# A change to a kernel

A Trainium2 kernel in raw Bass. Each change is traced through the code before it is run; then its result is given, and at the end why.

## The inputs

From the reference program:

~~~python
kernel_name = 'mk_xattn_ffn_d1_seqx_r8_b2b9db'
~~~

The reference program's inputs, by name, type and shape:

~~~text
x: float32 [8, 128, 512]
ctx_4096: float32 [8, 128, 512]
mask_BxSxS2_ff0: float32 [8, 128, 128]
L0_xattn_wq: float32 [512, 4096]
L0_xattn_wk: float32 [512, 1024]
L0_xattn_wv: float32 [512, 1024]
L0_xattn_wo: float32 [4096, 512]
L0_ffn_gate_w: int32 [512, 1792]
L0_ffn_gate_z: int32 [4, 1792]
L0_ffn_gate_s: float32 [4, 1792]
L0_ffn_up_w: int32 [512, 1792]
L0_ffn_up_z: int32 [4, 1792]
L0_ffn_up_s: float32 [4, 1792]
L0_ffn_down_w: int32 [1792, 512]
L0_ffn_down_z: int32 [14, 512]
L0_ffn_down_s: float32 [14, 512]
~~~

## The kernel

This version passes the check below. Parts that the changes do not touch are left out, as marked.

~~~python
from contextlib import ExitStack
import numpy as np
import concourse.bass as bass
from concourse import mybir
F32 = mybir.dt.float32
F32R = mybir.dt.float32r
I32 = mybir.dt.int32
ALU = mybir.AluOpType
ACT = mybir.ActivationFunctionType
RMAX = bass.bass_isa.ReduceOp.max
P = 128
B = 8
SEQ = 128
DM = 512
KT = DM // P
DK = 128
GROUPS = 8
HPG = 4
HB = B // 2
TOK = HB * SEQ
TILES = GROUPS * B
FF = 1792
FT = FF // (2 * P)
NW = 6
EPS = 1e-5
ROPE_BASE = 10000.0
SCALE = float(DK) ** -0.5
CHUNKS = 6
POS_K, POS_V = 0, 4
HEAD_OF = {1: 0, 2: 1, 3: 2, 5: 3}
ROPE_ORDER = {0: 0, 1: 1, 2: 2, 3: 3, 5: 4}
CHUNKS_AT = ((0, 1), (2,), (3, 4), (5,))
CONVERT_AT = {1: (0, 1), 2: (2,), 3: (3, 4), 4: (5,)}
def wait_pos(e, sem, value):
    if isinstance(value, int) and value <= 0:
        return
    e.wait_ge(sem, value)
def build(nc, x, ctx, mask, wq, wk, wv, wo, gate_w, gate_z, gate_s, up_w, up_z, up_s,
          down_w, down_z, down_s, cos_in, sin_in, out):
    with ExitStack() as top:
        def sb(stack, name, shape, dt=F32):
            return stack.enter_context(nc.sbuf_tensor(name, shape, dt))
        def sem(name):
            return top.enter_context(nc.semaphore(name))
# ... lines 45 to 47 left out
        Qf = sb(top, "Qf", [P, 2, HB, HPG, SEQ])
# ... lines 49 to 60 left out
        with ExitStack() as a:
# ... lines 62 to 69 left out
            Q_hi = sb(a, "Q_hi", [P, 2, HPG * SEQ], F32R)
            Q_lo = sb(a, "Q_lo", [P, 2, HPG * SEQ], F32R)
            K_hi = sb(a, "K_hi", [P, 2, HB, SEQ], F32R)
            K_lo = sb(a, "K_lo", [P, 2, HB, SEQ], F32R)
            V_hi = sb(a, "V_hi", [P, 2, HB, DK], F32R)
            V_lo = sb(a, "V_lo", [P, 2, HB, DK], F32R)
            maskT = sb(a, "maskT", [P, B, SEQ])
            kvf = sb(a, "kvf", [P, TOK])
            rot = sb(a, "rot", [P, TOK])
            sc = sb(a, "sc", [P, 2, HPG * SEQ])
            smax = sb(a, "smax", [P, HPG * SEQ])
            P_hi = sb(a, "P_hi", [P, 2, HPG * SEQ], F32R)
            P_lo = sb(a, "P_lo", [P, 2, HPG * SEQ], F32R)
            seed = sb(a, "seed", [P, HPG * SEQ])
            nrec = sb(a, "nrec", [P, HPG * SEQ])
            On = sb(a, "On", [P, HPG * SEQ])
            O_hi = sb(a, "O_hi", [P, HPG * SEQ], F32R)
            O_lo = sb(a, "O_lo", [P, HPG * SEQ], F32R)
        mask_raw = (seed, nrec)
        with ExitStack() as f:
            F_w = sb(f, "F_w", [P, NW, DM])
            F_z = sb(f, "F_z", [P, NW, DM], I32)
# ... lines 92 to 98 left out
        ps = top.enter_context(nc.psum_tensor("ps", [P, 8, 512], F32))
        BANK_PROJ, BANK_SC, BANK_PV, BANK_SUM, BANK_OP, BANK_VT = 0, 2, 4, 5, 6, 7
        JOB_BANKS = (2, 3, 4, 5)
        BANK_GATE, BANK_UP, BANK_DOWN = 0, 2, 4
# ... lines 103 to 108 left out
        s_job, s_job_hi, s_job_lo = sem("s_job"), sem("s_job_hi"), sem("s_job_lo")
        s_raw = [sem("s_raw0"), sem("s_raw1")]
        s_whi, s_wlo = sem("s_whi"), sem("s_wlo")
        s_wo_raw, s_wo_hi, s_wo_lo = sem("s_wo_raw"), sem("s_wo_hi"), sem("s_wo_lo")
        s_proj, s_rot, s_roped = sem("s_proj"), sem("s_rot"), sem("s_roped")
        s_rope_cos, s_rope_sin = sem("s_rope_cos"), sem("s_rope_sin")
        s_khi, s_klo = sem("s_khi"), sem("s_klo")
        s_vcopy, s_vt, s_vhi, s_vlo = sem("s_vcopy"), sem("s_vt"), sem("s_vhi"), sem("s_vlo")
        s_qhi, s_qlo = sem("s_qhi"), sem("s_qlo")
        s_scores, s_masked, s_max_go = sem("s_scores"), sem("s_masked"), sem("s_max_go")
        s_max, s_shift = sem("s_max"), sem("s_shift")
        s_exp, s_phi, s_plo = sem("s_exp"), sem("s_phi"), sem("s_plo")
        s_sum, s_pv, s_ln, s_seed = sem("s_sum"), sem("s_pv"), sem("s_ln"), sem("s_seed")
        s_newton, s_on, s_ohi, s_olo = sem("s_newton"), sem("s_on"), sem("s_ohi"), sem("s_olo")
        s_op, s_acc = sem("s_op"), sem("s_acc")
        s_fin = [sem(f"s_fin{m}") for m in range(NW)]
        s_fsub, s_fmul, s_fhi, s_flo = sem("s_fsub"), sem("s_fmul"), sem("s_fhi"), sem("s_flo")
        s_gu, s_silu, s_h, s_hhi, s_hlo = sem("s_gu"), sem("s_silu"), sem("s_h"), sem("s_hhi"), sem("s_hlo")
        s_down, s_facc, s_out = sem("s_down"), sem("s_facc"), sem("s_out")
        JOBS = [("c", b) for b in range(HB)] + [("x", b) for b in range(HB)] + [("m", 0)]
        FIRST_JOBS = len(JOBS)
        JOBS += [("c", b) for b in range(HB, B)] + [("x", b) for b in range(HB, B)] + [("m", 1)]
        ATT_JOBS = len(JOBS)
        JOBS += [("y", b) for b in range(B)]
        def lo_jobs(n):
            return sum(what != "m" for what, _ in JOBS[:n])
        STAGED = [n for n, (what, _) in enumerate(JOBS) if what != "m"]
        def stage_of(n):
            return stage[:, STAGED.index(n) % 4, :]
        def staged_before(n):
            k = STAGED.index(n) - 4
            return STAGED[k] if k >= 0 else None
        def normalised_before(n):
            return sum(what in "xy" for what, _ in JOBS[:n])
# ... lines 143 to 149 left out
        sin_b = sinT[:, :].unsqueeze(1).broadcast_to([P, HB, SEQ])
        def by_batch(ap):
            return ap.rearrange("p (b q) -> p b q", b=HB)
        def read_chunk_wait(e, c_unit, pos):
            if pos == POS_V:
                wait_pos(e, s_vcopy, c_unit + 1)
            else:
                wait_pos(e, s_rope_cos, 5 * c_unit + ROPE_ORDER[pos] + 1)
        block = top.enter_context(nc.Block())
        @block.sync
        def _(sp):
            def load_piece(group, pos):
                wait_pos(sp, s_wlo, CHUNKS * group + pos - 1)
                if pos == POS_K:
                    src = wk_v[:, :, bass.ds(group * DK, DK)]
                elif pos == POS_V:
                    src = wv_v[:, :, bass.ds(group * DK, DK)]
                else:
                    src = wq_v[:, :, bass.ds((group * HPG + HEAD_OF[pos]) * DK, DK)]
                sp.dma_start(W_raw[:, pos % 2], src).then_inc(s_raw[pos % 2], 16)
            def load_wo(group):
                wait_pos(sp, s_wo_lo, HPG * group)
                sp.dma_start(wo_raw[:, :, :], wo_v[:, bass.ds(group * HPG, HPG), :]).then_inc(s_wo_raw, 16)
            for b in range(HB):
                sp.dma_start(stage[:, b, :], ctx[b]).then_inc(s_c[b], 16)
# ... lines 175 to 223 left out
        def _(pool):
            nc.gpsimd.memset(ones_f[:, :], 1.0).then_inc(s_ones_f, 1)
            nc.gpsimd.memset(ident[:, :], 0.0).then_inc(s_ident, 1)
            pool.wait_ge(s_ident, 1)
            nc.gpsimd.affine_select(out=ident[:, :], in_=ident[:, :], compare_op=ALU.not_equal, fill=1.0,
                                    base=0, pattern=[[-1, P]], channel_multiplier=1).then_inc(s_ident, 1)
            def split_piece(group, pos):
                pool.wait_ge(s_whi, group * CHUNKS + pos + 1)
                nc.gpsimd.tensor_tensor(W_lo[:, pos], W_raw[:, pos % 2], W_hi[:, pos].bitcast(F32),
                                        ALU.subtract).then_inc(s_wlo, 1)
            def tile(g, k, last=False):
                s = g * B + k
                pool.wait_ge(s_masked, s + 1)
                wait_pos(pool, s_shift, s)
                pool.sem_inc(s_max_go, 1)
                nc.gpsimd.partition_all_reduce(smax[:, :], sc[:, k % 2, :], P, RMAX).then_inc(s_max, 1)
                pool.wait_ge(s_max, s + 1)
                nc.gpsimd.tensor_tensor(sc[:, k % 2, :], sc[:, k % 2, :], smax[:, :],
                                        ALU.subtract).then_inc(s_shift, 1)
                if not last:
                    for pos in CONVERT_AT.get(k, ()):
                        split_piece(g + 1, pos)
            for pos in range(CHUNKS):
                split_piece(0, pos)
            with pool.Fori(0, GROUPS - 1) as g:
                for k in range(B):
                    tile(g, k)
            for k in range(B):
                tile(GROUPS - 1, k, last=True)
            def scale_piece(t, m):
                pool.wait_ge(s_fsub, t * NW + m + 1)
                nc.gpsimd.tensor_tensor(F_w[:, m, :], F_w[:, m, :], F_s[:, m, :], ALU.mult).then_inc(s_fmul, 1)
            for m in (0, 1):
                scale_piece(0, m)
            with pool.Fori(0, FT - 1) as t:
                for m in (2, 3, 4, 5):
                    scale_piece(t, m)
                for m in (0, 1):
                    scale_piece(t + 1, m)
            for m in (2, 3, 4, 5):
                scale_piece(FT - 1, m)
        @block.scalar
        def _(act):
            def job(n):
                what, b = JOBS[n]
                bank = ps[:, JOB_BANKS[n % 4], :]
                act.wait_ge(s_job, n + 1)
                if what == "m":
                    nc.scalar.copy(maskT[:, b * HB:(b + 1) * HB, :], by_batch(bank)).then_inc(s_job_hi, 1)
                else:
                    dst = cT_hi if what == "c" else xT_hi
                    nc.scalar.copy(dst[:, :, b * SEQ:(b + 1) * SEQ], by_batch(bank)).then_inc(s_job_hi, 1)
            def whi(group, pos):
                act.wait_ge(s_raw[pos % 2], (group * 3 + pos // 2 + 1) * 16)
                wait_pos(act, s_proj, CHUNKS * (2 * group - 1) + pos + 1)
                nc.scalar.copy(W_hi[:, pos], W_raw[:, pos % 2]).then_inc(s_whi, 1)
            def wo_hi_part(group, h):
                act.wait_ge(s_wo_raw, group * 16 + 16)
                wait_pos(act, s_op, group * B)
                nc.scalar.copy(wo_hi[:, h, :], wo_raw[:, h, :]).then_inc(s_wo_hi, 1)
            def swap_halves(unit, pos):
                r = unit * 5 + ROPE_ORDER[pos]
                act.wait_ge(s_proj, unit * CHUNKS + pos + 1)
                wait_pos(act, s_roped, r)
                bank, H = ps[:, BANK_PROJ + pos % 2, :], DK // 2
                nc.scalar.copy(rot[0:H, :], bank[H:DK, :])
                nc.scalar.copy(rot[H:DK, :], bank[0:H, :]).then_inc(s_rot, 1)
            def khi(unit, buf):
                act.wait_ge(s_roped, unit * 5 + 1)
                wait_pos(act, s_scores, unit * HB - HB)
                nc.scalar.copy(K_hi[:, buf].rearrange("p b q -> p (b q)"), kvf[:, :]).then_inc(s_khi, 1)
            def vcopy(unit):
                act.wait_ge(s_proj, unit * CHUNKS + POS_V + 1)
                act.wait_ge(s_klo, unit + 1)
                nc.scalar.copy(kvf[:, :], ps[:, BANK_PROJ + POS_V % 2, :]).then_inc(s_vcopy, 1)
            def vhi(unit, buf):
                act.wait_ge(s_vt, unit + 1)
                wait_pos(act, s_pv, unit * HB - HB)
                nc.scalar.copy(V_hi[:, buf], by_batch(ps[:, BANK_VT, :])).then_inc(s_vhi, 1)
            def qhi(s, unit, k):
                act.wait_ge(s_roped, unit * 5 + 5)
                wait_pos(act, s_scores, s - 1)
                nc.scalar.copy(Q_hi[:, k % 2, :],
                               Qf[:, (k // HB) % 2, k % HB].rearrange("p h q -> p (h q)")).then_inc(s_qhi, 1)
            def ohi(s):
                act.wait_ge(s_on, s + 1)
                wait_pos(act, s_op, s)
                nc.scalar.copy(O_hi[:, :], On[:, :]).then_inc(s_ohi, 1)
            def probs(s, k):
                act.wait_ge(s_shift, s + 1)
                nc.scalar.activation(sc[:, k % 2, :], sc[:, k % 2, :], ACT.Exp).then_inc(s_exp, 1)
                act.wait_ge(s_exp, s + 1)
                wait_pos(act, s_pv, s - 1)
                nc.scalar.copy(P_hi[:, k % 2, :], sc[:, k % 2, :]).then_inc(s_phi, 1)
            def recip_seed(s):
                act.wait_ge(s_sum, s + 1)
                wait_pos(act, s_newton, s * 2)
                nc.scalar.activation(seed[:, :], ps[:, BANK_SUM, :], ACT.Ln).then_inc(s_ln, 1)
                act.wait_ge(s_ln, s + 1)
                nc.scalar.activation(seed[:, :], seed[:, :], ACT.Exp, scale=-1.0).then_inc(s_seed, 1)
            def tile(g, k, first=False, last=False):
                s = g * B + k
                nxt = g * 2 + k // HB + 1
                i = k % HB
                projecting = not (last and k >= HB)
                if not (first and k < 1):
                    probs(s - 1, k - 1)
                if not (first and k < 2):
                    ohi(s - 2)
                if i < HB - 1:
                    qhi(s + 1, g * 2 + (k + 1) // HB, k + 1)
                if projecting:
                    if i == 3:
                        vhi(nxt, (k // HB + 1) % 2)
                    for pos in CHUNKS_AT[i]:
                        if pos != POS_V:
                            swap_halves(nxt, pos)
                    if i == 1:
                        khi(nxt, (k // HB + 1) % 2)
                    if i == 2:
                        vcopy(nxt)
                if k == 2:
                    for h in range(HPG):
                        wo_hi_part(g, h)
                if i == HB - 1 and not (last and k == B - 1):
                    qhi(s + 1, g * 2 + (k + 1) // HB, k + 1)
                if not last:
                    for pos in CONVERT_AT.get(k, ()):
                        whi(g + 1, pos)
                if not (first and k < 1):
                    recip_seed(s - 1)
            act.wait_ge(s_chain, 2 * B + 1)
            nc.scalar.activation(sd[:, :], veps[:, :], ACT.Sqrt).then_inc(s_sqrt, 1)
            act.preload_act_table_set("natural_log_exp_and_others")
            act.wait_ge(s_ones_f, 1)
            nc.scalar.copy(ones[:, :], ones_f[:, :]).then_inc(s_ones, 1)
            for n in range(FIRST_JOBS):
                job(n)
                if n < CHUNKS:
                    whi(0, n)
            for pos in (0, 1):
                swap_halves(0, pos)
            khi(0, 0)
            for pos in (2, 3):
                swap_halves(0, pos)
            vcopy(0)
            swap_halves(0, 5)
            for n in range(FIRST_JOBS, ATT_JOBS):
                job(n)
            vhi(0, 0)
            qhi(0, 0, 0)
            for k in range(B):
                tile(0, k, first=True)
            with act.Fori(1, GROUPS - 1) as g:
                for k in range(B):
                    tile(g, k)
            for k in range(B):
                tile(GROUPS - 1, k, last=True)
            probs(TILES - 1, B - 1)
            ohi(TILES - 2)
# ... lines 384 to 388 left out
            def fhi(t, m):
                act.wait_ge(s_fmul, t * NW + m + 1)
                if m < 4:
                    wait_pos(act, s_gu, t * 4 - 2 + 2 * (m // 2))
                else:
                    wait_pos(act, s_down, t * B)
                nc.scalar.copy(G_hi[:, m, :], F_w[:, m, :]).then_inc(s_fhi, 1)
            def silu(t, q):
                act.wait_ge(s_gu, t * 4 + q + 1)
                wait_pos(act, s_h, t * 4 + q)
                nc.scalar.activation(sg[:, :], ps[:, BANK_GATE + q % 2, :], ACT.Silu).then_inc(s_silu, 1)
            def hhi(t, q):
                i2, half = q // 2, q % 2
                act.wait_ge(s_h, t * 4 + q + 1)
                wait_pos(act, s_down, t * B - HB + half * HB)
                nc.scalar.copy(h_hi[:, i2, half * TOK:(half + 1) * TOK], hf[:, :]).then_inc(s_hhi, 1)
            def step(t, last=False):
                for q in range(4):
                    silu(t, q)
# ... lines 408 to 426 left out
        def _(dve):
            chain = [0]
            def link(ins):
                chain[0] += 1
                ins.then_inc(s_chain, 1)
            def settle():
                dve.wait_ge(s_chain, chain[0])
            def statistics(second):
                for b in range(B):
                    if second:
                        if b == 0:
                            dve.wait_ge(s_acc, TILES)
                    else:
                        dve.wait_ge(s_x[b], 16)
                    link(nc.vector.bn_stats(bn[:, b, :], acc[:, b, :]))
                settle()
                for b in range(B):
                    link(nc.vector.bn_aggr(mv[:, b, :], bn[:, b, :]))
                settle()
                link(nc.vector.tensor_scalar(veps[:, :], mv[:, :, 1], EPS, None, ALU.add))
            def inverse_deviation(count):
                dve.wait_ge(s_sqrt, count)
                link(nc.vector.reciprocal(rstd[:, :], sd[:, :]))
                settle()
                link(nc.vector.tensor_tensor(nt[:, :], rstd[:, :], rstd[:, :], ALU.mult))
                settle()
                link(nc.vector.tensor_tensor(nt[:, :], nt[:, :], veps[:, :], ALU.mult))
                settle()
                link(nc.vector.tensor_scalar(nt[:, :], nt[:, :], -0.5, 1.5, ALU.mult, ALU.add))
                settle()
                nc.vector.tensor_tensor(rstd[:, :], rstd[:, :], nt[:, :], ALU.mult).then_inc(s_rstd, 1)
                dve.wait_ge(s_rstd, count)
            def normalise(n):
                b = JOBS[n][1]
                if staged_before(n) is not None:
                    dve.wait_ge(s_job, staged_before(n) + 1)
                nc.vector.tensor_scalar(stage_of(n), acc[:, b, :], mv[:, b, 0:1], rstd[:, b:b + 1],
                                        ALU.subtract, ALU.mult).then_inc(s_xn, 1)
            def job_lo(n):
                what, b = JOBS[n]
                if what == "m":
                    return
                hi, lo = (cT_hi, cT_lo) if what == "c" else (xT_hi, xT_lo)
                cols = slice(b * SEQ, (b + 1) * SEQ)
                dve.wait_ge(s_job_hi, n + 1)
                nc.vector.tensor_tensor(lo[:, :, cols], by_batch(ps[:, JOB_BANKS[n % 4], :]),
                                        hi[:, :, cols].bitcast(F32), ALU.subtract).then_inc(s_job_lo, 1)
            def rope(unit, pos, buf):
                r = unit * 5 + ROPE_ORDER[pos]
                bank = by_batch(ps[:, BANK_PROJ + pos % 2, :])
                dst = by_batch(kvf[:, :]) if pos == POS_K else Qf[:, buf, :, HEAD_OF[pos], :]
                rot_v = by_batch(rot[:, :])
                dve.wait_ge(s_rot, r + 1)
                if pos == POS_K:
                    wait_pos(dve, s_vt, unit)
                else:
                    wait_pos(dve, s_qlo, unit * HB - HB)
                nc.vector.tensor_tensor(dst, bank, cos_b, ALU.mult).then_inc(s_rope_cos, 1)
                nc.vector.tensor_tensor(rot_v, rot_v, sin_b, ALU.mult).then_inc(s_rope_sin, 1)
                dve.wait_ge(s_rope_cos, r + 1)
                dve.wait_ge(s_rope_sin, r + 1)
                nc.vector.tensor_tensor(dst, dst, rot_v, ALU.add).then_inc(s_roped, 1)
            def klo(unit, buf):
                dve.wait_ge(s_khi, unit + 1)
                nc.vector.tensor_tensor(K_lo[:, buf].rearrange("p b q -> p (b q)"), kvf[:, :],
                                        K_hi[:, buf].rearrange("p b q -> p (b q)").bitcast(F32),
                                        ALU.subtract).then_inc(s_klo, 1)
            def vlo(unit, buf):
                dve.wait_ge(s_vhi, unit + 1)
                nc.vector.tensor_tensor(V_lo[:, buf], by_batch(ps[:, BANK_VT, :]), V_hi[:, buf].bitcast(F32),
                                        ALU.subtract).then_inc(s_vlo, 1)
            def qlo(s, k):
                dve.wait_ge(s_qhi, s + 1)
                nc.vector.tensor_tensor(Q_lo[:, k % 2, :],
                                        Qf[:, (k // HB) % 2, k % HB].rearrange("p h q -> p (h q)"),
                                        Q_hi[:, k % 2, :].bitcast(F32), ALU.subtract).then_inc(s_qlo, 1)
            def masked(s, k):
                dve.wait_ge(s_scores, s + 1)
                wait_pos(dve, s_plo, s - 1)
                nc.vector.scalar_tensor_tensor(
                    out=sc[:, k % 2, :].rearrange("p (h q) -> p h q", h=HPG),
                    in0=ps[:, BANK_SC + k % 2, :].rearrange("p (h q) -> p h q", h=HPG), scalar=SCALE,
                    in1=maskT[:, k, :].unsqueeze(1).broadcast_to([P, HPG, SEQ]),
                    op0=ALU.mult, op1=ALU.add).then_inc(s_masked, 1)
            def plo(s, k):
                dve.wait_ge(s_phi, s + 1)
                nc.vector.tensor_tensor(P_lo[:, k % 2, :], sc[:, k % 2, :], P_hi[:, k % 2, :].bitcast(F32),
                                        ALU.subtract).then_inc(s_plo, 1)
            def normalised_output(s):
                dve.wait_ge(s_seed, s + 1)
                wait_pos(dve, s_on, s)
                nc.vector.tensor_tensor(nrec[:, :], ps[:, BANK_SUM, :], seed[:, :], ALU.mult).then_inc(s_newton, 1)
                dve.wait_ge(s_newton, s * 2 + 1)
                nc.vector.scalar_tensor_tensor(out=nrec[:, :], in0=nrec[:, :], scalar=-2.0, in1=seed[:, :],
                                               op0=ALU.add, op1=ALU.mult).then_inc(s_newton, 1)
                dve.wait_ge(s_newton, s * 2 + 2)
                dve.wait_ge(s_pv, s + 1)
                wait_pos(dve, s_olo, s)
                nc.vector.scalar_tensor_tensor(out=On[:, :], in0=ps[:, BANK_PV, :], scalar=-1.0, in1=nrec[:, :],
                                               op0=ALU.mult, op1=ALU.mult).then_inc(s_on, 1)
            def olo(s):
                dve.wait_ge(s_ohi, s + 1)
                nc.vector.tensor_tensor(O_lo[:, :], On[:, :], O_hi[:, :].bitcast(F32),
                                        ALU.subtract).then_inc(s_olo, 1)
            def add_attention(s, k):
                dve.wait_ge(s_op, s + 1)
                wait_pos(dve, s_acc, s - 3)
                nc.vector.tensor_tensor(acc[:, k, :], ps[:, BANK_OP, :], acc[:, k, :], ALU.add).then_inc(s_acc, 1)
            def wo_lo_part(group, h):
                dve.wait_ge(s_wo_hi, group * HPG + h + 1)
                nc.vector.tensor_tensor(wo_lo[:, h, :], wo_raw[:, h, :], wo_hi[:, h, :].bitcast(F32),
                                        ALU.subtract).then_inc(s_wo_lo, 1)
            def tile(g, k, first=False, last=False):
                s = g * B + k
                nxt = g * 2 + k // HB + 1
                i = k % HB
                projecting = not (last and k >= HB)
                masked(s, k)
                if not (first and k < 1):
                    plo(s - 1, k - 1)
                if not (first and k < 2):
                    olo(s - 2)
                if i < HB - 1:
                    qlo(s + 1, k + 1)
                if not (first and k < 3):
                    add_attention(s - 3, (k - 3) % B)
                if projecting:
                    if i == 3:
                        vlo(nxt, (k // HB + 1) % 2)
                    for pos in CHUNKS_AT[i]:
                        if pos != POS_V:
                            rope(nxt, pos, (k // HB + 1) % 2)
                    if i == 1:
                        klo(nxt, (k // HB + 1) % 2)
                if k == 2:
                    for h in range(HPG):
                        wo_lo_part(g, h)
                if i == HB - 1 and not (last and k == B - 1):
                    qlo(s + 1, k + 1)
                if not (first and k < 1):
                    normalised_output(s - 1)
            statistics(False)
            for n in range(HB):
                job_lo(n)
            inverse_deviation(1)
# ... lines 572 to 574 left out
            for n in range(HB, FIRST_JOBS):
                job_lo(n)
            dve.wait_ge(s_const, 32)
            rope(0, 0, 0)
            rope(0, 1, 0)
            klo(0, 0)
            for pos in (2, 3, 5):
                rope(0, pos, 0)
            for n in range(FIRST_JOBS, ATT_JOBS):
                if JOBS[n][0] == "c":
                    job_lo(n)
            for n in range(FIRST_JOBS, ATT_JOBS):
                if JOBS[n][0] == "x":
                    normalise(n)
            for n in range(FIRST_JOBS, ATT_JOBS):
                if JOBS[n][0] == "x":
                    job_lo(n)
            vlo(0, 0)
            qlo(0, 0)
            for k in range(B):
                tile(0, k, first=True)
            with dve.Fori(1, GROUPS - 1) as g:
                for k in range(B):
                    tile(g, k)
            for k in range(B):
# ... lines 600 to 607 left out
            def fsub(t, m):
                dve.wait_ge(s_fin[m], t * 48 + 48)
                nc.vector.tensor_tensor(F_w[:, m, :], F_w[:, m, :].bitcast(I32), F_z[:, m, :],
                                        ALU.subtract).then_inc(s_fsub, 1)
            def flo(t, m):
                dve.wait_ge(s_fhi, t * NW + m + 1)
                nc.vector.tensor_tensor(G_lo[:, m, :], F_w[:, m, :], G_hi[:, m, :].bitcast(F32),
                                        ALU.subtract).then_inc(s_flo, 1)
            def h_mul(t, q):
                dve.wait_ge(s_silu, t * 4 + q + 1)
                wait_pos(dve, s_hlo, t * 4 + q)
                nc.vector.tensor_tensor(hf[:, :], ps[:, BANK_UP + q % 2, :], sg[:, :], ALU.mult).then_inc(s_h, 1)
            def h_split(t, q):
                i2, cols = q // 2, slice((q % 2) * TOK, (q % 2 + 1) * TOK)
                dve.wait_ge(s_hhi, t * 4 + q + 1)
                nc.vector.tensor_tensor(h_lo[:, i2, cols], hf[:, :], h_hi[:, i2, cols].bitcast(F32),
                                        ALU.subtract).then_inc(s_hlo, 1)
            def add_ffn(t, half):
                for b in range(HB):
                    dve.wait_ge(s_down, t * B + half * HB + b + 1)
                    wait_pos(dve, s_facc, t * B + half * HB + b - 3)
                    nc.vector.tensor_tensor(acc[:, half * HB + b, :], ps[:, BANK_DOWN + b, :],
                                            acc[:, half * HB + b, :], ALU.add).then_inc(s_facc, 1)
            def step(t, first=False, last=False):
                fsub(t, 2)
                fsub(t, 3)
# ... lines 634 to 676 left out
        def _(pe):
            def split_product(bank, terms):
                n = len(terms)
                for t, (l_hi, l_lo, r_hi, r_lo) in enumerate(terms):
                    nc.tensor.matmul(bank, l_lo, r_hi, start=(t == 0), stop=False)
                    nc.tensor.matmul(bank, l_hi, r_lo, start=False, stop=False)
                    last = nc.tensor.matmul(bank, l_hi, r_hi, start=False, stop=(t == n - 1))
                return last
            def job(n):
                what, b = JOBS[n]
                if what == "c":
                    pe.wait_ge(s_c[b % HB], 16 * (b // HB + 1))
                elif what == "m":
                    pe.wait_ge(s_m[b], 16)
                else:
                    pe.wait_ge(s_xn, normalised_before(n) + 1)
                if n >= 4:
                    pe.wait_ge(s_job_hi, n - 3)
                    pe.wait_ge(s_job_lo, lo_jobs(n - 3))
                src = mask_raw[b][:, :] if what == "m" else stage_of(n)
                for t in range(4):
                    last = nc.tensor.transpose(ps[:, JOB_BANKS[n % 4], t * P:(t + 1) * P],
                                               src[:, t * P:(t + 1) * P], ident[:, :])
                last.then_inc(s_job, 1)
            def project(unit, pos, half):
                pe.wait_ge(s_wlo, (unit - half) * (CHUNKS // 2) + pos + 1)
                before = pos - 2
                if before >= 0:
                    read_chunk_wait(pe, unit, before)
                elif not (isinstance(unit, int) and unit == 0):
                    read_chunk_wait(pe, unit - 1, before + CHUNKS)
                src_hi, src_lo = (cT_hi, cT_lo) if pos in (POS_K, POS_V) else (xT_hi, xT_lo)
                cols = slice(half * TOK, (half + 1) * TOK)
                split_product(ps[:, BANK_PROJ + pos % 2, :],
                              [(W_hi[:, pos, t, :], W_lo[:, pos, t, :], src_hi[:, t, cols], src_lo[:, t, cols])
                               for t in range(KT)]).then_inc(s_proj, 1)
            def transpose_v(unit):
                pe.wait_ge(s_vcopy, unit + 1)
                wait_pos(pe, s_vlo, unit)
                for b in range(HB):
                    last = nc.tensor.transpose(ps[:, BANK_VT, b * DK:(b + 1) * DK],
                                               kvf[:, b * SEQ:(b + 1) * SEQ], ident[:, :])
                last.then_inc(s_vt, 1)
            def scores(s, unit, k):
                buf = (k // HB) % 2
                pe.wait_ge(s_qlo, s + 1)
                if k % HB == 0:
                    pe.wait_ge(s_klo, unit + 1)
                wait_pos(pe, s_masked, s - 1)
                split_product(ps[:, BANK_SC + k % 2, :],
                              [(K_hi[:, buf, k % HB, :], K_lo[:, buf, k % HB, :],
                                Q_hi[:, k % 2, :], Q_lo[:, k % 2, :])]).then_inc(s_scores, 1)
            def sum_and_pv(s, unit, k):
                buf = (k // HB) % 2
                pe.wait_ge(s_plo, s + 1)
                wait_pos(pe, s_on, s)
                nc.tensor.matmul(ps[:, BANK_SUM, :], ones[:, :], P_lo[:, k % 2, :], start=True, stop=False)
                nc.tensor.matmul(ps[:, BANK_SUM, :], ones[:, :], P_hi[:, k % 2, :], start=False,
                                 stop=True).then_inc(s_sum, 1)
                if k % HB == 0:
                    pe.wait_ge(s_vlo, unit + 1)
                split_product(ps[:, BANK_PV, :],
                              [(V_hi[:, buf, k % HB, :], V_lo[:, buf, k % HB, :],
                                P_hi[:, k % 2, :], P_lo[:, k % 2, :])]).then_inc(s_pv, 1)
            def output_projection(s, group, k):
                pe.wait_ge(s_olo, s + 1)
                if k == 0:
                    pe.wait_ge(s_wo_lo, group * HPG + HPG)
                wait_pos(pe, s_acc, s)
                split_product(ps[:, BANK_OP, :],
                              [(O_hi[:, h * SEQ:(h + 1) * SEQ], O_lo[:, h * SEQ:(h + 1) * SEQ],
                                wo_hi[:, h, :], wo_lo[:, h, :]) for h in range(HPG)]).then_inc(s_op, 1)
            def tile(g, k, first=False, last=False):
                s = g * B + k
                nxt = g * 2 + k // HB + 1
                i = k % HB
                projecting = not (last and k >= HB)
                scores(s, g * 2 + k // HB, k)
                if projecting:
                    if i == 3:
                        transpose_v(nxt)
                    for pos in CHUNKS_AT[i]:
                        project(nxt, pos, (k // HB + 1) % 2)
                if not (first and k < 1):
                    sum_and_pv(s - 1, g * 2 + (k - 1) // HB, (k - 1) % B)
                if not (first and k < 2):
                    output_projection(s - 2, g if k >= 2 else g - 1, (k - 2) % B)
            pe.wait_ge(s_ident, 2)
            for n in range(FIRST_JOBS):
                job(n)
            pe.wait_ge(s_job_lo, lo_jobs(FIRST_JOBS))
            for pos in range(CHUNKS):
                project(0, pos, 0)
            for n in range(FIRST_JOBS, ATT_JOBS):
                job(n)
            transpose_v(0)
            pe.wait_ge(s_job_lo, lo_jobs(ATT_JOBS))
            pe.wait_ge(s_job_hi, ATT_JOBS)
            pe.wait_ge(s_ones, 1)
            for k in range(B):
                tile(0, k, first=True)
            with pe.Fori(1, GROUPS - 1) as g:
                for k in range(B):
# ... lines 780 to 788 left out
            def gate_up(t, q):
                i2, half = q // 2, q % 2
                pe.wait_ge(s_flo, t * NW + 2 * i2 + 2)
                wait_pos(pe, s_h, t * 4 + q - 1)
                cols = slice(half * TOK, (half + 1) * TOK)
                for m, bank in ((2 * i2, BANK_GATE), (2 * i2 + 1, BANK_UP)):
                    last = split_product(ps[:, bank + q % 2, :],
                                         [(G_hi[:, m, k * P:(k + 1) * P], G_lo[:, m, k * P:(k + 1) * P],
                                           xT_hi[:, k, cols], xT_lo[:, k, cols]) for k in range(KT)])
                last.then_inc(s_gu, 1)
            def down(t, half):
                pe.wait_ge(s_flo, t * NW + NW)
                pe.wait_ge(s_hlo, t * 4 + 3 + half)
                for b in range(HB):
                    wait_pos(pe, s_facc, t * B + half * HB + b - 3)
                    rows = slice(half * TOK + b * SEQ, half * TOK + (b + 1) * SEQ)
                    split_product(ps[:, BANK_DOWN + b, :],
                                  [(h_hi[:, i2, rows], h_lo[:, i2, rows], G_hi[:, 4 + i2, :], G_lo[:, 4 + i2, :])
                                   for i2 in range(2)]).then_inc(s_down, 1)
            def step(t, first=False):
                gate_up(t, 0)
                if not first:
                    down(t - 1, 1)
                gate_up(t, 1)
                gate_up(t, 2)
                gate_up(t, 3)
                down(t, 0)
# ... lines 816 to 819 left out
_INS = ["x", "ctx_4096", "mask_BxSxS2_ff0", "L0_xattn_wq", "L0_xattn_wk", "L0_xattn_wv", "L0_xattn_wo",
        "L0_ffn_gate_w", "L0_ffn_gate_z", "L0_ffn_gate_s", "L0_ffn_up_w", "L0_ffn_up_z", "L0_ffn_up_s",
        "L0_ffn_down_w", "L0_ffn_down_z", "L0_ffn_down_s"]
def rope_tables():
    inv = (np.float32(1.0) / np.float32(ROPE_BASE) ** (np.arange(0, DK, 2, dtype=np.float32) / np.float32(DK)))
    ang = inv[:, None] * np.arange(SEQ, dtype=np.float32)[None, :]
    cos, sin = np.cos(ang), np.sin(ang)
    return (np.ascontiguousarray(np.concatenate([cos, cos], 0), np.float32),
            np.ascontiguousarray(np.concatenate([-sin, sin], 0), np.float32))
def kernel(**inputs):
# ... lines 830 to 833 left out
    for name in _INS:
        arr = np.ascontiguousarray(inputs[name])
        arrays[f"in_{name}"] = arr
        args.append(nc.dram_tensor(f"in_{name}", arr.shape, mybir.dt.from_np(arr.dtype), kind="ExternalInput").ap())
    for name, arr in zip(("cos", "sin"), rope_tables()):
        arrays[f"in_{name}"] = arr
        args.append(nc.dram_tensor(f"in_{name}", arr.shape, F32, kind="ExternalInput").ap())
    args.append(nc.dram_tensor("out_0", (B, SEQ, DM), F32, kind="ExternalOutput").ap())
# ... lines 842 to 845 left out
~~~

## The check

Each version is built for the chip and then run in the instruction-level simulator with its race detector on. The run must end, and the outputs must be finite and agree with the reference within bounds. A version can fail by a data race, a semaphore race, a deadlock, NaN or inf, wrong values, a read of memory that it has not written, or a refusal by the build. The simulator fills memory that was never written with NaN and refuses most reads of bytes that still belong to an earlier tile. The race detector takes semaphore waits and drains, with what follows from them, as order. Queue order serves between TensorE's matmuls and transposes, except in the row-tile case below; on another engine it does not order a compute instruction's write after an earlier compute instruction's read, whatever the distance. It also counts as data races, when nothing orders them, two engines on one PSUM bank and 32-partition quadrant, reads included; two matmuls from different row tiles of one tiling mode into one bank and quadrant; and two Pool instructions in which different Q7 cores both read or both write the same 16 partitions, the cores being counted from each operand's start partition. A wait on an engine's compute instruction covers its earlier compute instructions. Most reads of SBUF or PSUM bytes last written under another tensor's name are refused, padding included.

## Change 1, to the kernel above

~~~diff
--- before.py
+++ after.py
@@ -26,11 +26,10 @@
 ROPE_BASE = 10000.0
 SCALE = float(DK) ** -0.5
 CHUNKS = 6
-POS_K, POS_V = 0, 4
-HEAD_OF = {1: 0, 2: 1, 3: 2, 5: 3}
-ROPE_ORDER = {0: 0, 1: 1, 2: 2, 3: 3, 5: 4}
-CHUNKS_AT = ((0, 1), (2,), (3, 4), (5,))
-CONVERT_AT = {1: (0, 1), 2: (2,), 3: (3, 4), 4: (5,)}
+POS_K, POS_V = 0, 5
+HEAD_OF = {1: 0, 2: 1, 3: 2, 4: 3}
+CHUNKS_AT = ((0, 1), (2, 3), (4,), (5,))
+CONVERT_AT = {1: (0, 1), 2: (2, 3), 3: (4,), 4: (5,)}
 def wait_pos(e, sem, value):
     if isinstance(value, int) and value <= 0:
         return
@@ -75,14 +74,13 @@
             V_lo = sb(a, "V_lo", [P, 2, HB, DK], F32R)
             maskT = sb(a, "maskT", [P, B, SEQ])
             kvf = sb(a, "kvf", [P, TOK])
-            rot = sb(a, "rot", [P, TOK])
+            rot = sb(a, "rot", [P, 2, TOK])
             sc = sb(a, "sc", [P, 2, HPG * SEQ])
             smax = sb(a, "smax", [P, HPG * SEQ])
             P_hi = sb(a, "P_hi", [P, 2, HPG * SEQ], F32R)
             P_lo = sb(a, "P_lo", [P, 2, HPG * SEQ], F32R)
             seed = sb(a, "seed", [P, HPG * SEQ])
             nrec = sb(a, "nrec", [P, HPG * SEQ])
-            On = sb(a, "On", [P, HPG * SEQ])
             O_hi = sb(a, "O_hi", [P, HPG * SEQ], F32R)
             O_lo = sb(a, "O_lo", [P, HPG * SEQ], F32R)
         mask_raw = (seed, nrec)
@@ -114,7 +112,7 @@
         s_rope_cos, s_rope_sin = sem("s_rope_cos"), sem("s_rope_sin")
         s_khi, s_klo = sem("s_khi"), sem("s_klo")
         s_vcopy, s_vt, s_vhi, s_vlo = sem("s_vcopy"), sem("s_vt"), sem("s_vhi"), sem("s_vlo")
-        s_qhi, s_qlo = sem("s_qhi"), sem("s_qlo")
+        s_qhi, s_qlo, s_qlo_first = sem("s_qhi"), sem("s_qlo"), sem("s_qlo_first")
         s_scores, s_masked, s_max_go = sem("s_scores"), sem("s_masked"), sem("s_max_go")
         s_max, s_shift = sem("s_max"), sem("s_shift")
         s_exp, s_phi, s_plo = sem("s_exp"), sem("s_phi"), sem("s_plo")
@@ -154,7 +152,7 @@
             if pos == POS_V:
                 wait_pos(e, s_vcopy, c_unit + 1)
             else:
-                wait_pos(e, s_rope_cos, 5 * c_unit + ROPE_ORDER[pos] + 1)
+                wait_pos(e, s_rope_cos, 5 * c_unit + pos + 1)
         block = top.enter_context(nc.Block())
         @block.sync
         def _(sp):
@@ -231,6 +229,11 @@
                 pool.wait_ge(s_whi, group * CHUNKS + pos + 1)
                 nc.gpsimd.tensor_tensor(W_lo[:, pos], W_raw[:, pos % 2], W_hi[:, pos].bitcast(F32),
                                         ALU.subtract).then_inc(s_wlo, 1)
+            def qlo(s, k):
+                pool.wait_ge(s_qhi, s + 1)
+                nc.gpsimd.tensor_tensor(Q_lo[:, k % 2, :],
+                                        Qf[:, (k // HB) % 2, k % HB].rearrange("p h q -> p (h q)"),
+                                        Q_hi[:, k % 2, :].bitcast(F32), ALU.subtract).then_inc(s_qlo, 1)
             def tile(g, k, last=False):
                 s = g * B + k
                 pool.wait_ge(s_masked, s + 1)
@@ -240,11 +243,16 @@
                 pool.wait_ge(s_max, s + 1)
                 nc.gpsimd.tensor_tensor(sc[:, k % 2, :], sc[:, k % 2, :], smax[:, :],
                                         ALU.subtract).then_inc(s_shift, 1)
+                if k % HB < 2:
+                    qlo(s + 2, k + 2)
+                elif k % HB == HB - 1 and not (last and k == B - 1):
+                    qlo(s + 2, k + 2)
                 if not last:
                     for pos in CONVERT_AT.get(k, ()):
                         split_piece(g + 1, pos)
             for pos in range(CHUNKS):
                 split_piece(0, pos)
+            qlo(1, 1)
             with pool.Fori(0, GROUPS - 1) as g:
                 for k in range(B):
                     tile(g, k)
@@ -281,13 +289,14 @@
                 act.wait_ge(s_wo_raw, group * 16 + 16)
                 wait_pos(act, s_op, group * B)
                 nc.scalar.copy(wo_hi[:, h, :], wo_raw[:, h, :]).then_inc(s_wo_hi, 1)
-            def swap_halves(unit, pos):
-                r = unit * 5 + ROPE_ORDER[pos]
+            def swap_halves(unit, pos, buf):
+                r = unit * 5 + pos
                 act.wait_ge(s_proj, unit * CHUNKS + pos + 1)
-                wait_pos(act, s_roped, r)
+                wait_pos(act, s_roped, r - 1)
+                rot_v = rot[:, (buf + pos) % 2, :]
                 bank, H = ps[:, BANK_PROJ + pos % 2, :], DK // 2
-                nc.scalar.copy(rot[0:H, :], bank[H:DK, :])
-                nc.scalar.copy(rot[H:DK, :], bank[0:H, :]).then_inc(s_rot, 1)
+                nc.scalar.copy(rot_v[0:H, :], bank[H:DK, :])
+                nc.scalar.copy(rot_v[H:DK, :], bank[0:H, :]).then_inc(s_rot, 1)
             def khi(unit, buf):
                 act.wait_ge(s_roped, unit * 5 + 1)
                 wait_pos(act, s_scores, unit * HB - HB)
@@ -308,7 +317,7 @@
             def ohi(s):
                 act.wait_ge(s_on, s + 1)
                 wait_pos(act, s_op, s)
-                nc.scalar.copy(O_hi[:, :], On[:, :]).then_inc(s_ohi, 1)
+                nc.scalar.copy(O_hi[:, :], nrec[:, :]).then_inc(s_ohi, 1)
             def probs(s, k):
                 act.wait_ge(s_shift, s + 1)
                 nc.scalar.activation(sc[:, k % 2, :], sc[:, k % 2, :], ACT.Exp).then_inc(s_exp, 1)
@@ -330,28 +339,29 @@
                     probs(s - 1, k - 1)
                 if not (first and k < 2):
                     ohi(s - 2)
-                if i < HB - 1:
-                    qhi(s + 1, g * 2 + (k + 1) // HB, k + 1)
-                if projecting:
-                    if i == 3:
-                        vhi(nxt, (k // HB + 1) % 2)
-                    for pos in CHUNKS_AT[i]:
-                        if pos != POS_V:
-                            swap_halves(nxt, pos)
-                    if i == 1:
-                        khi(nxt, (k // HB + 1) % 2)
-                    if i == 2:
-                        vcopy(nxt)
                 if k == 2:
                     for h in range(HPG):
                         wo_hi_part(g, h)
+                if i == 0:
+                    vhi(g * 2 + k // HB, k // HB)
+                if i < 2:
+                    qhi(s + 2, g * 2 + k // HB, k + 2)
+                if projecting:
+                    for pos in CHUNKS_AT[i]:
+                        if pos != POS_V:
+                            swap_halves(nxt, pos, (k // HB + 1) % 2)
+                    if i == 1:
+                        khi(nxt, (k // HB + 1) % 2)
                 if i == HB - 1 and not (last and k == B - 1):
-                    qhi(s + 1, g * 2 + (k + 1) // HB, k + 1)
+                    qhi(s + 1, nxt, k + 1)
+                    qhi(s + 2, nxt, k + 2)
+                if not (first and k < 1):
+                    recip_seed(s - 1)
+                if projecting and i == HB - 1:
+                    vcopy(nxt)
                 if not last:
                     for pos in CONVERT_AT.get(k, ()):
                         whi(g + 1, pos)
-                if not (first and k < 1):
-                    recip_seed(s - 1)
             act.wait_ge(s_chain, 2 * B + 1)
             nc.scalar.activation(sd[:, :], veps[:, :], ACT.Sqrt).then_inc(s_sqrt, 1)
             act.preload_act_table_set("natural_log_exp_and_others")
@@ -362,16 +372,15 @@
                 if n < CHUNKS:
                     whi(0, n)
             for pos in (0, 1):
-                swap_halves(0, pos)
+                swap_halves(0, pos, 0)
             khi(0, 0)
-            for pos in (2, 3):
-                swap_halves(0, pos)
+            for pos in (2, 3, 4):
+                swap_halves(0, pos, 0)
             vcopy(0)
-            swap_halves(0, 5)
             for n in range(FIRST_JOBS, ATT_JOBS):
                 job(n)
-            vhi(0, 0)
             qhi(0, 0, 0)
+            qhi(1, 0, 1)
             for k in range(B):
                 tile(0, k, first=True)
             with act.Fori(1, GROUPS - 1) as g:
@@ -472,15 +481,15 @@
                 nc.vector.tensor_tensor(lo[:, :, cols], by_batch(ps[:, JOB_BANKS[n % 4], :]),
                                         hi[:, :, cols].bitcast(F32), ALU.subtract).then_inc(s_job_lo, 1)
             def rope(unit, pos, buf):
-                r = unit * 5 + ROPE_ORDER[pos]
+                r = unit * 5 + pos
                 bank = by_batch(ps[:, BANK_PROJ + pos % 2, :])
                 dst = by_batch(kvf[:, :]) if pos == POS_K else Qf[:, buf, :, HEAD_OF[pos], :]
-                rot_v = by_batch(rot[:, :])
+                rot_v = by_batch(rot[:, (buf + pos) % 2, :])
                 dve.wait_ge(s_rot, r + 1)
                 if pos == POS_K:
                     wait_pos(dve, s_vt, unit)
                 else:
-                    wait_pos(dve, s_qlo, unit * HB - HB)
+                    wait_pos(dve, s_qlo, (unit - 1) * (HB - 1))
                 nc.vector.tensor_tensor(dst, bank, cos_b, ALU.mult).then_inc(s_rope_cos, 1)
                 nc.vector.tensor_tensor(rot_v, rot_v, sin_b, ALU.mult).then_inc(s_rope_sin, 1)
                 dve.wait_ge(s_rope_cos, r + 1)
@@ -495,11 +504,11 @@
                 dve.wait_ge(s_vhi, unit + 1)
                 nc.vector.tensor_tensor(V_lo[:, buf], by_batch(ps[:, BANK_VT, :]), V_hi[:, buf].bitcast(F32),
                                         ALU.subtract).then_inc(s_vlo, 1)
-            def qlo(s, k):
+            def qlo_first(s, unit, k):
                 dve.wait_ge(s_qhi, s + 1)
                 nc.vector.tensor_tensor(Q_lo[:, k % 2, :],
                                         Qf[:, (k // HB) % 2, k % HB].rearrange("p h q -> p (h q)"),
-                                        Q_hi[:, k % 2, :].bitcast(F32), ALU.subtract).then_inc(s_qlo, 1)
+                                        Q_hi[:, k % 2, :].bitcast(F32), ALU.subtract).then_inc(s_qlo_first, 1)
             def masked(s, k):
                 dve.wait_ge(s_scores, s + 1)
                 wait_pos(dve, s_plo, s - 1)
@@ -514,19 +523,18 @@
                                         ALU.subtract).then_inc(s_plo, 1)
             def normalised_output(s):
                 dve.wait_ge(s_seed, s + 1)
-                wait_pos(dve, s_on, s)
+                wait_pos(dve, s_olo, s)
                 nc.vector.tensor_tensor(nrec[:, :], ps[:, BANK_SUM, :], seed[:, :], ALU.mult).then_inc(s_newton, 1)
                 dve.wait_ge(s_newton, s * 2 + 1)
                 nc.vector.scalar_tensor_tensor(out=nrec[:, :], in0=nrec[:, :], scalar=-2.0, in1=seed[:, :],
                                                op0=ALU.add, op1=ALU.mult).then_inc(s_newton, 1)
                 dve.wait_ge(s_newton, s * 2 + 2)
                 dve.wait_ge(s_pv, s + 1)
-                wait_pos(dve, s_olo, s)
-                nc.vector.scalar_tensor_tensor(out=On[:, :], in0=ps[:, BANK_PV, :], scalar=-1.0, in1=nrec[:, :],
+                nc.vector.scalar_tensor_tensor(out=nrec[:, :], in0=ps[:, BANK_PV, :], scalar=-1.0, in1=nrec[:, :],
                                                op0=ALU.mult, op1=ALU.mult).then_inc(s_on, 1)
             def olo(s):
                 dve.wait_ge(s_ohi, s + 1)
-                nc.vector.tensor_tensor(O_lo[:, :], On[:, :], O_hi[:, :].bitcast(F32),
+                nc.vector.tensor_tensor(O_lo[:, :], nrec[:, :], O_hi[:, :].bitcast(F32),
                                         ALU.subtract).then_inc(s_olo, 1)
             def add_attention(s, k):
                 dve.wait_ge(s_op, s + 1)
@@ -546,23 +554,21 @@
                     plo(s - 1, k - 1)
                 if not (first and k < 2):
                     olo(s - 2)
-                if i < HB - 1:
-                    qlo(s + 1, k + 1)
+                if k == 2:
+                    for h in range(HPG):
+                        wo_lo_part(g, h)
                 if not (first and k < 3):
                     add_attention(s - 3, (k - 3) % B)
+                if i == 0:
+                    vlo(g * 2 + k // HB, k // HB)
                 if projecting:
-                    if i == 3:
-                        vlo(nxt, (k // HB + 1) % 2)
                     for pos in CHUNKS_AT[i]:
                         if pos != POS_V:
                             rope(nxt, pos, (k // HB + 1) % 2)
                     if i == 1:
                         klo(nxt, (k // HB + 1) % 2)
-                if k == 2:
-                    for h in range(HPG):
-                        wo_lo_part(g, h)
                 if i == HB - 1 and not (last and k == B - 1):
-                    qlo(s + 1, k + 1)
+                    qlo_first(s + 1, nxt, k + 1)
                 if not (first and k < 1):
                     normalised_output(s - 1)
             statistics(False)
@@ -578,7 +584,7 @@
             rope(0, 0, 0)
             rope(0, 1, 0)
             klo(0, 0)
-            for pos in (2, 3, 5):
+            for pos in (2, 3, 4):
                 rope(0, pos, 0)
             for n in range(FIRST_JOBS, ATT_JOBS):
                 if JOBS[n][0] == "c":
@@ -589,8 +595,7 @@
             for n in range(FIRST_JOBS, ATT_JOBS):
                 if JOBS[n][0] == "x":
                     job_lo(n)
-            vlo(0, 0)
-            qlo(0, 0)
+            qlo_first(0, 0, 0)
             for k in range(B):
                 tile(0, k, first=True)
             with dve.Fori(1, GROUPS - 1) as g:
@@ -719,9 +724,11 @@
                 last.then_inc(s_vt, 1)
             def scores(s, unit, k):
                 buf = (k // HB) % 2
-                pe.wait_ge(s_qlo, s + 1)
                 if k % HB == 0:
+                    pe.wait_ge(s_qlo_first, unit + 1)
                     pe.wait_ge(s_klo, unit + 1)
+                else:
+                    pe.wait_ge(s_qlo, unit * (HB - 1) + k % HB)
                 wait_pos(pe, s_masked, s - 1)
                 split_product(ps[:, BANK_SC + k % 2, :],
                               [(K_hi[:, buf, k % HB, :], K_lo[:, buf, k % HB, :],
@@ -752,9 +759,9 @@
                 i = k % HB
                 projecting = not (last and k >= HB)
                 scores(s, g * 2 + k // HB, k)
+                if i == 0:
+                    transpose_v(g * 2 + k // HB)
                 if projecting:
-                    if i == 3:
-                        transpose_v(nxt)
                     for pos in CHUNKS_AT[i]:
                         project(nxt, pos, (k // HB + 1) % 2)
                 if not (first and k < 1):
@@ -769,7 +776,6 @@
                 project(0, pos, 0)
             for n in range(FIRST_JOBS, ATT_JOBS):
                 job(n)
-            transpose_v(0)
             pe.wait_ge(s_job_lo, lo_jobs(ATT_JOBS))
             pe.wait_ge(s_job_hi, ATT_JOBS)
             pe.wait_ge(s_ones, 1)
~~~

### Trace

1. Hunks in order.
   - Constants: V moves from chunk 4 to chunk 5, heads take chunks 1 to 4, and `ROPE_ORDER` goes. `CHUNKS_AT` and `CONVERT_AT` are regrouped.
   - `rot` gains two slots and `On` goes.
   - `s_qlo_first` is new, and `read_chunk_wait` uses `pos`.
   - Pool gains `qlo`, called after the shift and once in the prologue.
   - ACT: `swap_halves` waits `r - 1`; `ohi` reads `nrec`; `vhi` moves to i=0, `vcopy` to i=3, `qhi` to two tiles ahead; `recip_seed` comes before `vcopy` and `whi`.
   - DVE: `rope` slot and Q wait; `qlo_first`; `normalised_output` in place; `wo_lo_part` and `vlo` earlier.
   - PE: `scores` waits on two semaphores, and `transpose_v` moves to i=0.

2. Space and slices. `rot` grows by 2 KiB per partition and `On` releases 2 KiB, so the total is unchanged. `O_hi` and `O_lo` keep their offsets, and only the buffers between move. `rot[:, x, :]` is a two-dimensional view, sliced as `bank` already is.

3. Are the chunk banks freed correctly? Chunk p uses bank p%2.
   - Unit u, chunk 2 waits `s_rope_cos >= 5u+1`, chunk 3 waits 5u+2, chunk 4 waits 5u+3, chunk 5 waits 5u+4.
   - Next unit's chunk 0 waits for chunk 4, count 5u+5. Chunk 1 waits for V by `s_vcopy >= u+1`.
   - Each rope waits `s_rot` first, so the ACT bank read is covered too.

4. Does the weight conversion still follow its users? `whi(g+1,pos)` waits `s_proj >= 6(2g+1)+pos+1`. The second-half projections run at k=0 for (0,1), k=1 for (2,3), k=2 for 4 and k=3 for 5; conversions run at k=1, 2, 3 and 4, one tile later. Raw pieces 2 and 3, needed at k=2, require splits 0 and 1, which Pool does at k=1. The next group's projections start at k=4 and need splits 0 and 1; chunk 5 is split at k=4 and used at k=7. Part of the SP issue loop is left out; the printed waits show no cycle.

5. Can ACT overwrite a `rot` slot in use? The slot is (buf+pos)%2 and r=5u+pos, with buf=u%2, so the slot is r%2. Its last user was r-2, finished at `s_roped >= r-1`, exactly the wait. First trips: r=0 and 1 need nothing; r=2 waits 1. Unit 1, chunk 0 has r=5, slot 1, and waits 4, which covers r=3. `by_batch(rot[:, (buf + pos) % 2, :])` selects the same slot.

6. Is `nrec` safe as both reciprocal and result? For tile s the first write waits `wait_pos(dve, s_olo, s)`, so `olo(s-1)` has read it. That `olo` waited `s_ohi`, so ACT has read it as well, and through `s_on` the earlier final product is complete. The in-place product waits `s_newton >= 2s+2`. `tile` issues `olo(s-2)` before `normalised_output(s-1)`, which waits `s_olo >= s-1`, so the wait can be met. The tail is partly left out, but the previous function contained the same `s_olo` wait. The mask parked in `nrec` is transposed before any scores, hence long before tile 0's result.

7. Do Q splits match tile numbers? ACT issues `qhi` 0 and 1 in the prologue, then 2 at tile 0, 3 at tile 1, and 4 and 5 at tile 3. At k=7 the arguments 8 and 9 index Qf buffer 0, heads blocks 0 and 1, slots 0 and 1. Pool issues `qlo` 1, 2, 3, then 5 at tile 3, 6 at tile 4, 7 at tile 5: three per unit, every i except 0. DVE issues 0, 4, 8 by `qlo_first`. PE waits `s_qlo >= 3u+i`: tile 1 needs 1, tile 5 needs 4, tile 63 needs 48. For i=0 it waits `s_qlo_first >= u+1`. Each semaphore has one incrementing engine, so no wait mixes sources. In the last group, k=3 still prepares tile 60 (ACT and DVE) and tile 61 (ACT and Pool), and k=7 prepares nothing, on all three engines.

8. Are the Q_hi and Q_lo slots free at their writes? `qhi(s)` waits `s_scores >= s-1`, thus tile s-2 is scored; those scores waited for that tile's low split. The low split of s waits `s_qhi >= s+1` and inherits this, across Pool and DVE alike.

9. Is Qf rewritten too early? `rope` for unit u waits `s_qlo >= 3(u-1)`, all Pool reads through unit u-2. The last of these waited for `qhi` at i=3, covering the ACT reads. Could the DVE read in `qlo_first` remain unordered, since DVE queue order does not serve? That `qhi` at i=3 waited for scores of i=1, queued behind scores of i=0, which waited `s_qlo_first`. The chain returns to DVE through Pool. Unit 1 writes buffer 1, which holds no earlier unit's Q; unit 2 waits 3.

10. Is Pool legal for `qlo`? All operands are SBUF, all start at partition 0, and the output type is that of the existing `W_lo` split. The Trainium skill's GPSIMD page says consecutive Pool instructions do not synchronise the cores, but each core here touches its own 16 partitions, and the values come through `s_qhi`.

11. V and `kvf`. `vcopy(u)` waits the V projection and `s_klo >= u+1`, and `klo` waited `khi`. `transpose_v(u)` waits `s_vcopy >= u+1`. The next K rope waits `s_vt >= u+1`, so it cannot overwrite V before transposition. Bank 7 is rewritten only after `s_vlo >= u`. `vhi` waits `s_pv >= 4u-4`, freeing the buffer last used by unit u-2; `vlo` follows it. `sum_and_pv` at i=0 waits `s_vlo >= u+1`, and is issued one tile later.

12. Does the new placement cycle? At tile 4:
   - PE needs scores(4), whose first Q split comes from DVE tile 3, then `vcopy(1)` from ACT tile 3.
   - ACT tile 3 needs scores(3), `s_sum` for tile 2 and chunk 5 of unit 1, all from PE tile 3.
   - ACT tile 4 needs `s_shift` of tile 3 and `s_on` of tile 2, then `s_vt` from PE tile 4 before its projections; DVE's `vlo` follows `vhi`.
   - Pool tile 3, after its shift, needs `qhi(5)`, which needs only ropes through DVE tile 2 and scores(3).
   - Pool tile 4 needs `qhi(6)`, after `vhi` in ACT tile 4, which needs shift 3 and not Pool's later work.

   Each dependency points to an earlier tile or earlier in the same tile. At k=2, `wo_hi_part` waits `s_op >= 8g`, met in PE tile k=1; `wo_lo_part` follows it, and PE's projection waits for it before DVE needs the result.

13. Prologue and phase end. Pool stops at `qlo(1,1)` until `s_qhi >= 2`; ACT reaches that without further Pool work. PE waits every job read before tile 0. For the FFN, bank 1's last ACT read is covered by `transpose_v(15)` waiting `s_vcopy >= 16`; bank 0's rope by unit 15's Q chain; bank 7 by `s_vlo >= 16`. The FFN load waits are left out and cannot be judged.

14. No fault follows from the printed lines. The riskiest access is DVE rewriting Qf after reads on three engines; `wait_pos(dve, s_qlo, (unit - 1) * (HB - 1))` closes it through the scores chain. The forecast is a pass, with residual risk in the omitted code.

Verdict before the run: it passes the check (chance of passing: 87 in 100).

### Result

The version passed the check.

## Why change 1 passed

A near version was refused by the build:

~~~text
AssertionError: ran out of SBUF while allocating tensor O_lo (dt.float32r[128, 512]); need 2048B, have 992B (base=228352, top=229344)
  line 850, in kernel: build(nc, *args)
  line 86, in build: O_lo = sb(a, "O_lo", [P, HPG * SEQ], F32R)
  line 41, in sb: return stack.enter_context(nc.sbuf_tensor(name, shape, dt))
~~~

From that version to this one:

~~~diff
--- before.py
+++ after.py
@@ -82,5 +82,4 @@
             seed = sb(a, "seed", [P, HPG * SEQ])
             nrec = sb(a, "nrec", [P, HPG * SEQ])
-            On = sb(a, "On", [P, HPG * SEQ])
             O_hi = sb(a, "O_hi", [P, HPG * SEQ], F32R)
             O_lo = sb(a, "O_lo", [P, HPG * SEQ], F32R)
@@ -319,5 +318,5 @@
                 act.wait_ge(s_on, s + 1)
                 wait_pos(act, s_op, s)
-                nc.scalar.copy(O_hi[:, :], On[:, :]).then_inc(s_ohi, 1)
+                nc.scalar.copy(O_hi[:, :], nrec[:, :]).then_inc(s_ohi, 1)
             def probs(s, k):
                 act.wait_ge(s_shift, s + 1)
@@ -525,5 +524,5 @@
             def normalised_output(s):
                 dve.wait_ge(s_seed, s + 1)
-                wait_pos(dve, s_on, s)
+                wait_pos(dve, s_olo, s)
                 nc.vector.tensor_tensor(nrec[:, :], ps[:, BANK_SUM, :], seed[:, :], ALU.mult).then_inc(s_newton, 1)
                 dve.wait_ge(s_newton, s * 2 + 1)
@@ -532,10 +531,9 @@
                 dve.wait_ge(s_newton, s * 2 + 2)
                 dve.wait_ge(s_pv, s + 1)
-                wait_pos(dve, s_olo, s)
-                nc.vector.scalar_tensor_tensor(out=On[:, :], in0=ps[:, BANK_PV, :], scalar=-1.0, in1=nrec[:, :],
+                nc.vector.scalar_tensor_tensor(out=nrec[:, :], in0=ps[:, BANK_PV, :], scalar=-1.0, in1=nrec[:, :],
                                                op0=ALU.mult, op1=ALU.mult).then_inc(s_on, 1)
             def olo(s):
                 dve.wait_ge(s_ohi, s + 1)
-                nc.vector.tensor_tensor(O_lo[:, :], On[:, :], O_hi[:, :].bitcast(F32),
+                nc.vector.tensor_tensor(O_lo[:, :], nrec[:, :], O_hi[:, :].bitcast(F32),
                                         ALU.subtract).then_inc(s_olo, 1)
             def add_attention(s, k):
~~~

The place where the change could most easily have broken is space. `rot` goes from `[P, TOK]` to `[P, 2, TOK]`: 512 × 4 = 2048 B more per partition. The deleted `On = sb(a, "On", [P, HPG * SEQ])` gives back exactly 2048 B.

The near version keeps `On`. Its message puts `O_lo` at base 228352 with top 229344, so 992 B remain where 2048 B are needed: 1056 B short. Without `On` the base is 226304, `O_lo` ends at 228352, and 992 B stay free. The deciding rule, that the tensors must end at or below that top, comes from the message.

Removing `On` makes `nrec` hold the result as well. `wait_pos(dve, s_olo, s)`, now before the first write of `nrec`, keeps that right: `olo(s-1)` has read it, and that `olo` waited `s_ohi`, so the ACT copy has too. The old `wait_pos(dve, s_on, s)` at that place would not order either read. The near version stopped in the build, so `nrec` without the moved wait is not run.

On a chip. No chip run of this version is shown, and a pass in the simulator leaves that open.

The trace in hindsight. The forecast was right. Step 2 decided it: it set the growth of `rot` against the release of `On`. Step 6 closed the reuse of `nrec`.

Step 1 lists "`wo_lo_part` and `vlo` earlier". That holds for `wo_lo_part` only: `vlo` of a unit moves from i=3 of the tile before it (for unit 0, from the prologue) to i=0 of the unit itself, so it is issued later. Step 11 follows the new place, so the verdict does not change.

Step 7 says "heads blocks 0 and 1"; `k % HB` indexes the `HB` dimension of `Qf`, so these are batch entries.

Step 12 says qhi(5) "needs only ropes through DVE tile 2 and scores(3)". On ACT it also stands behind `probs(2)`, waiting `s_shift >= 3`, and `ohi(1)`, waiting `s_on >= 2`. Both come from work issued earlier, so no cycle follows.

Steps 4, 6 and 13 touch left-out SP, tail and FFN lines; the pass settles those doubts for the simulator.

To carry over. When a change doubles one buffer and pays by merging two others, add up the bytes against the allocator's top, then check that the first write of the merged buffer waits for the last reader of its former contents on every engine.
